# A change to a kernel

A Trainium2 kernel in raw Bass. Each change is traced through the code before it is run; then its result is given, and at the end why.

## The inputs

From the reference program:

~~~python
kernel_name = 'mk_xattn_ffn_d1_seqx_r8_4cdfe2'
~~~

The reference program's inputs, by name, type and shape:

~~~text
x: float32 [8, 128, 128]
ctx_1024: float32 [8, 128, 128]
L0_xattn_igate_w: float32 [8, 384]
L0_xattn_igate_b: float32 [8]
L0_xattn_fgate_w: float32 [8, 384]
L0_xattn_fgate_b: float32 [8]
L0_xattn_ln_scale: float32 [128]
L0_ffn_expert_tokens: float32 [8, 128]
L0_ffn_W1: float32 [8, 128, 512]
L0_ffn_b1: float32 [8, 512]
L0_ffn_W2: float32 [8, 512, 512]
L0_ffn_b2: float32 [8, 512]
L0_ffn_W3: float32 [8, 512, 128]
L0_ffn_b3: float32 [8, 128]
~~~

## The kernel

This version passes the check below. Parts that the changes do not touch are left out, as marked.

~~~python
from collections import namedtuple
from contextlib import ExitStack
import numpy as np
import concourse.bass as bass
from concourse import mybir
F32 = mybir.dt.float32
F32R = mybir.dt.float32r
BF16 = mybir.dt.bfloat16
F16 = mybir.dt.float16
I32 = mybir.dt.int32
U32 = mybir.dt.uint32
ALU = mybir.AluOpType
ACT = mybir.ActivationFunctionType
AX = mybir.AxisListType
B, S, D = 8, 128, 128
NH = 8
DH = D // NH
BH = B * NH
NE = 8
HID = 512
MC = HID // 128
# ... lines 22 to 24 left out
EPS_LN = 1e-5
NEG = -1e38
MAIN = 320
CHUNKS = 9
GAP = 3 * 128 - MAIN
# ... lines 30 to 37 stand in the diff
ROUNDED = {1: (1, 3), 2: (0, 1, 2)}
LAYER = {1: slice(0, HID), 2: slice(HID, HID + MC * HID), 3: slice(HID + MC * HID, HID + MC * HID + MC * D)}
WCOLS = HID + MC * HID + MC * D
def build(nc, x, ctx, igw, igb, fgw, fgb, lns, et, W1, b1, W2, b2, W3, b3, out):
    es = ExitStack()
    with es:
        def sb(name, shape, dt=F32):
            return es.enter_context(nc.sbuf_tensor(name, shape, dt))
# ... lines 46 to 51 left out
        identf = sb("identf", [128, 128])
# ... lines 53 to 56 left out
        places = sb("places", [128, MAIN])
        iotab = sb("iotab", [128, 128], F16)
        hmask = sb("hmask", [128, NH])
        hpick = sb("hpick", [128, NH // 2])
        minus_half = sb("minus_half", [128, NH])
        tokval = sb("tokval", [128, B])
        padval = sb("padval", [128, NC // 3, 3])
        ebase = sb("ebase", [128, NE])
        zrow = sb("zrow", [128, D])
        ones64 = sb("ones64", [BH, S])
        onecol = sb("onecol", [128, 1])
# ... lines 68 to 77 stand in the diff
        ohk = sb("ohk", [128, B, 2, NE])
        maskb = sb("maskb", [128, B, NE], BF16)
        top = sb("top", [128, B, 8])
        topi = sb("topi", [128, B, 8], U32)
        rank_sb = sb("rank_sb", [128, B // 2, NE])
# ... lines 83 to 100 left out
        def at(name, shape, dt=F32):
            return attn.enter_context(nc.sbuf_tensor(name, shape, dt))
        xs = at("xs", [128, B, D])
        cs_in = at("cs_in", [128, B, D])
        qn = at("qn", [128, B, D])
        qT = at("qT", [128, B, S])
# ... lines 107 to 110 left out
        ve1 = at("ve1", [128, B])
        rs1 = at("rs1", [128, B])
# ... lines 113 to 130 left out
        fgt = gt("fgt", [BH, S])
        nabs = gt("nabs", [BH, S])
        expn = gt("expn", [BH, S])
# ... lines 134 to 139 left out
        hn = qT[:, 0:4, :].rearrange("p (a i) d -> p a i d", i=2)
        hl = qT[:, 4:8, :].rearrange("p (a i) d -> p a i d", i=2)
        mark = ExitStack()
        wq = mark.enter_context(nc.sbuf_tensor("wq", [128, B * (BH * 2 + NH)], F32))
# ... lines 144 to 164 stand in the diff
        xg = sb("xg", [128, 2, 3, D])
        xhi = sb("xhi", [128, MAIN], F32R)
        xlo = sb("xlo", [128, MAIN], F32R)
        g1 = sb("g1", [128, MC, MAIN])
        g1h = sb("g1h", [128, MC, MAIN], F32R)
        g1l = sb("g1l", [128, MC, MAIN], F32R)
        g2 = sb("g2", [128, MC, MAIN])
        g2h = sb("g2h", [128, MC, MAIN], F32R)
        g2l = sb("g2l", [128, MC, MAIN], F32R)
        yT = sb("yT", [128, MAIN])
        ys = sb("ys", [128, 2, 3, D])
# ... lines 176 to 188 stand in the diff
        r_turn r_whi r_wlo r_ids r_bias r_gathered r_xT r_xhi r_xlo r_l1 r_gelu1 r_g1h r_g1l
        r_l2 r_gelu2 r_g2h r_g2l r_l3 r_yT r_y r_ys r_added
# ... lines 191 to 210 left out
            return bank[(2 * b + half) % 3]
        arg_bank = bank[3:5]
# ... lines 213 to 224 stand in the diff
        def chosen(x, b):
            if b < B - 2:
                return qm_flat[:, MAIN * (6 * x + b):MAIN * (6 * x + b + 1)]
            return dec_flat[:, MAIN * (2 * x + b - 6):MAIN * (2 * x + b - 5)]
# ... lines 229 to 233 left out
        def _(sp):
# ... lines 235 to 238 left out
            for i in range(2):
                sp.dma_start(cs_in[:, i * half:(i + 1) * half, :],
                             ctx[i * half:(i + 1) * half].rearrange("b s d -> s b d")).then_inc(ctx_in[i], 16)
            for lo, rows, src in ((0, NE * MC, b1.rearrange("e (m p) -> (e m) p", p=128)),
# ... lines 243 to 249 stand in the diff
                    sp.wait_ge(s.rh_zero, 4)
                    for q in range(3):
                        sp.wait_ge(s.part_done, q + 1)
                        sp.dma_start(RH[3 * NH + q:3 * NH + q + 1, :, :], parts[BH:128, q, :]).then_inc(s.max_in, 16)
                    sp.wait_ge(s.lt_ones, 1)
                    for b in range(1, B):
                        sp.dma_start(LT[0:3 * NH, b, :], parts[NH * b:NH * b + NH, :, :]).then_inc(s.lt1_in if b == 1 else s.lt_in, 16)
                    sp.wait_ge(s.max_in, 16 * 3)
                    sp.wait_ge(s.lt_in, 16 * (B - 2))
                sp.dma_start(wraw[:, e, 0:HID], W1[e]).then_inc(w_in[e], 16)
                sp.dma_start(wraw[:, e, HID:HID + MC * HID].rearrange("p (k n) -> p k n", k=MC),
# ... lines 261 to 274 stand in the diff
            sp.wait_ge(s.added, 48 * NE)
        @block.gpsimd
        def _(pool):
            g = nc.gpsimd
            g.memset(onesb[:], 1.0).then_inc(s.ones_done, 1)
# ... lines 280 to 327 left out
            for i in range(2):
                pool.wait_ge(ctx_in[i], 16)
                g.tensor_copy(v1[:, 4 * i:4 * i + 4, :, 0:DH],
# ... lines 331 to 337 stand in the diff
                   allow_small_or_imprecise_dtypes=True).then_inc(s.iota_done, 1)
            g.iota(iotab[:], pattern=[[1, 128]], base=0, channel_multiplier=0,
                   allow_small_or_imprecise_dtypes=True).then_inc(s.iota_done, 1)
            g.iota(tokval[:], pattern=[[S, B]], base=-2 * T, channel_multiplier=1,
                   allow_small_or_imprecise_dtypes=True).then_inc(s.iota_done, 1)
            g.iota(padval[:], pattern=[[0, NC // 3], [128, 3]], base=-T, channel_multiplier=1,
# ... lines 344 to 363 stand in the diff
                    g.tensor_scalar(ohb[:, 2 * b + n, :], iotab[:], rf[:, b, n:n + 1], None, ALU.is_equal)\
                        .then_inc(s.onehots_pool, 1)
                    g.tensor_scalar(oha[:, 2 * b + n, :], iotab[:, 0:NC], cf[:, b, n:n + 1], tokval[:, b:b + 1],
                                    ALU.is_equal, ALU.mult).then_inc(s.onehots_pool, 1)
            def place_tokens(step):
# ... lines 369 to 381 left out
                else:
# ... lines 383 to 394 left out
                    pool.wait_ge(s.listing_pool, 9)
                    g.tensor_scalar(cf[:, 0:4, :], slf[:, 0:4, :], ROUND, -ROUND, ALU.add, ALU.add)\
                        .then_inc(s.listing_pool, 1)
                    pool.wait_ge(s.listing_pool, 10)
                    g.tensor_scalar(minus_row[:], cf[:, 0:4, :], -128.0, None, ALU.mult).then_inc(s.listing_pool, 1)
# ... lines 400 to 416 stand in the diff
                if e >= 4:
                    pool.wait_ge(s.xT_ps, e - 1)
                for c in range(3):
                    n = min(128, MAIN - 128 * c)
# ... lines 421 to 476 left out
        def _(act):
# ... lines 478 to 495 left out
            for src, ready, dst, done in ((bank[6], s.cT_ps, cT, s.cT_done), (bank[7], s.cT_ps, cT, s.cT_done),
                                          (bank[3], s.qT_ps, qT, s.qT_done), (bank[4], s.qT_ps, qT, s.qT_done)):
                i = 0 if src is bank[6] or src is bank[3] else 1
                act.wait_ge(ready, 4 * i + 4)
                a.activation(dst[:, 4 * i:4 * i + 4, :], src[:].rearrange("p (b t) -> p b t", t=S), ACT.Copy).then_inc(done, 1)
            act.wait_ge(s.hpick_done, 1)
# ... lines 502 to 510 stand in the diff
            act.wait_ge(s.mld_done, 1)
            a.activation(em[:], mld[:], ACT.Exp, scale=-1.0).then_inc(s.em_done, 1)
# ... lines 513 to 519 left out
            def weights_hi(e, layer, pieces=range(MC)):
# ... lines 521 to 524 left out
                done = (s.whi1_done, s.whi2_done, s.whi3_done)[layer - 1]
# ... lines 526 to 528 left out
            def decay(b):
                if b >= 2:
                    act.wait_ge(s.pv_ps, b - 1)
                for half in range(2):
# ... lines 533 to 547 stand in the diff
                act.wait_ge(s.selv_done, b // 2 + 1)
                a.activation(chosen(0, b), places[:], ACT.Abs, bias=selv[:, 0, b:b + 1], scale=-1.0).then_inc(s.sel_abs, 1)
                act.wait_ge(s.sel_abs, b + 1)
                a.activation(chosen(0, b), chosen(0, b), ACT.Relu, bias=1.0, scale=-1.0).then_inc(s.sel0_act, 1)
            NP = B // 2
            weights_hi(0, 1)
# ... lines 554 to 569 stand in the diff
                    select_heads(3)
                elif j == 1:
# ... lines 572 to 588 stand in the diff
                    (s.l1_ps, s.gelu1_done, s.g1l_done, s.g1h_act, g1, g1h, 0),
                    (s.l2_ps, s.gelu2_done, s.g2l_done, s.g2h_act, g2, g2h, 32))[layer - 1]
                for m in ms:
                    bias = smt[:, col + MC * e + m:col + MC * e + m + 1]
# ... lines 593 to 652 left out
            with act.If(most > MAIN):
                with act.Fori(0, NE) as e:
# ... lines 655 to 657 left out
                    for c in range(STEPS):
                        for psd, done, dst, col in ((s.r_l1, s.r_gelu1, g1, 0), (s.r_l2, s.r_gelu2, g2, MC)):
                            act.wait_ge(psd, STEPS * e + c + 1)
                            for m in range(MC):
                                a.activation(dst[:, m, 0:REST], bank[m][:, 0:REST], ACT.Gelu,
                                             bias=rbias[:, col + m:col + m + 1]).then_inc(done, 1)
        @block.vector
        def _(dve):
            v = nc.vector
            for i in range(2):
# ... lines 668 to 673 left out
                dve.wait_ge(s.mv1_done, 4 * i + 4)
                v.tensor_scalar_add(ve1[:, 4 * i:4 * i + 4], mv1[:, 4 * i:4 * i + 4, 1], EPS_LN).then_inc(s.ve1_done, 1)
            for b in range(B):
                if b % 4 == 0:
# ... lines 678 to 683 stand in the diff
                v.tensor_scalar(qm[:, h, 4:8, :], bank[4][:].rearrange("p (b t) -> p b t", t=S), hpick[:, h:h + 1], None,
                                ALU.mult).then_inc(s.qm_dve, 1)
# ... lines 686 to 698 stand in the diff
            dve.wait_ge(s.const_zero, 6)
            v.tensor_tensor_scan(lsum[:], ones64[:], logf[:], 0.0, ALU.mult, ALU.add).then_inc(s.scan_done, 1)
            dve.wait_ge(s.scan_done, 1)
            v.scalar_tensor_tensor(out=um[0:BH, :], in0=pv_bank[0][0:BH, 0:S], scalar=gbias[0:BH, :], in1=lsum[:],
# ... lines 703 to 711 left out
            v.tensor_tensor(um1[:], um[:], parts[:, 0, :], ALU.subtract).then_inc(s.um_done, 1)
            dve.wait_ge(s.um_done, 2)
# ... lines 714 to 724 stand in the diff
            dve.wait_ge(s.emTe_done, 1)
# ... lines 726 to 740 left out
            def normalise(j):
# ... lines 742 to 758 left out
                dve.wait_ge(s.hn_done, j + 1)
                for i in range(2):
                    v.bn_stats(st2[:, p, i, :], hn[:, p, i, :]).then_inc(s.st2_done, 1)
                for i in range(2):
# ... lines 763 to 769 stand in the diff
            def rows_wanted(r):
                if r == 1:
                    rk = rank_sb[:, 2:4, :]
                    dve.wait_ge(s.rank_kept, 1)
                else:
                    rk = rank_cols(r).rearrange("p (i e) -> p i e", e=NE)
                    dve.wait_ge(s.rank_ps, r + 1)
                v.scalar_tensor_tensor(out=selv[:, :, 2 * r:2 * r + 2].rearrange("p x b -> p b x"), in0=rk[:, :, 0:2], scalar=1.0,
                                       in1=maskb[:, 2 * r:2 * r + 2, 0:2], op0=ALU.add, op1=ALU.mult).then_inc(s.selv_done, 1)
            def choose_rows(x, b):
                dve.wait_ge(s.selv_done, b // 2 + 1)
                v.tensor_scalar(chosen(x, b), places[:], selv[:, x, b:b + 1], None, ALU.is_equal).then_inc(s.sel_dve, 1)
            def place_tokens():
                quad = slice(4, 8)
                rk = rank_cols(2, 2).rearrange("p (i e) -> p i e", e=NE)
                dve.wait_ge(s.rank_ps, NP)
                v.tensor_scalar(beyond[:, 1], rk, float(MAIN), float(GAP), ALU.is_ge, ALU.mult).then_inc(s.listing_done, 1)
                dve.wait_ge(s.listing_done, 1)
                v.tensor_tensor(beyond[:, 1], beyond[:, 1], rk, ALU.add).then_inc(s.listing_done, 1)
                dve.wait_ge(s.listing_done, 2)
                v.tensor_tensor(place[:, 1], beyond[:, 1], ebase[:].unsqueeze(1).to_broadcast([128, 4, NE]), ALU.add)\
                    .then_inc(s.listing_done, 1)
                dve.wait_ge(s.listing_done, 3)
                v.tensor_tensor(placed[:, 1], ohk[:, quad, :, :], place[:, 1].unsqueeze(2).to_broadcast([128, 4, 2, NE]),
                                ALU.mult).then_inc(s.listing_done, 1)
                dve.wait_ge(s.listing_done, 4)
                v.tensor_reduce(sl[:, quad, :], placed[:, 1], axis=AX.X, op=ALU.add).then_inc(s.listing_done, 1)
                dve.wait_ge(s.listing_done, 5)
                v.tensor_scalar(slf[:, quad, :], sl[:, quad, :], 1.0 / 128, -63.5 / 128, ALU.mult, ALU.add)\
                    .then_inc(s.listing_done, 1)
                dve.wait_ge(s.listing_done, 6)
                v.tensor_scalar(cf[:, quad, :], slf[:, quad, :], ROUND, -ROUND, ALU.add, ALU.add)\
                    .then_inc(s.listing_done, 1)
                dve.wait_ge(s.listing_done, 7)
                v.scalar_tensor_tensor(out=rf[:, quad, :], in0=cf[:, quad, :], scalar=-128.0, in1=sl[:, quad, :],
                                       op0=ALU.mult, op1=ALU.add).then_inc(s.rf_done, 1)
            def onehots(b):
                dve.wait_ge(s.rf_done, 1)
                for n in range(2):
                    v.tensor_scalar(ohb[:, 2 * b + n, :], iotab[:], rf[:, b, n:n + 1], None, ALU.is_equal)\
# ... lines 810 to 866 stand in the diff
                if j >= 1:
                    normalise(j - 1)
                weigh(2 * j + 1)
                if j == 0:
# ... lines 871 to 890 stand in the diff
                    .then_inc(s.cnt_done, 1)
                dve.wait_ge(s.cnt_done, 1)
                v.tensor_reduce(cntf[:], cnt8[:], axis=AX.X, op=ALU.max).then_inc(s.cnt_done, 1)
# ... lines 894 to 928 left out
            def rows_y(e):
                if e >= 2:
                    dve.wait_ge(s.added, 48 * (e - 1))
                if e == NE - 1:
                    for c in range(3):
                        dve.wait_ge(s.y_ps, e + 1 + c)
                        v.tensor_copy(ys[:, e % 2, c, :], y_bank(e, c)[:, 128 * c:128 * c + D]).then_inc(s.ys_done, 1)
                    return
# ... lines 937 to 944 stand in the diff
                onehots(b)
# ... lines 946 to 1002 left out
        def _(pe):
            t = nc.tensor
            def keep_warm(n, scratch=bank[2]):
                for _ in range(n):
                    t.matmul(scratch[:], onesb[:], onesb[:].unsqueeze(1).to_broadcast([128, 4, 128]), start=True, stop=True)
# ... lines 1008 to 1032 left out
            for b in range(B):
                if b % 4 == 0:
# ... lines 1035 to 1046 stand in the diff
                    pe.wait_ge(s.qm_dve, 4)
                for half in range(2):
                    if 2 * b + half >= 3:
                        pe.wait_ge(s.cw_done, 2 * b + half - 2)
                    rows = slice(64 * half, 64 * half + 64)
                    t.matmul(qk_bank(b, half)[:].rearrange("p (h t) -> p h t", t=S), cT[rows, b, :], qm[rows, :, b, :],
                             start=True, stop=True).then_inc(s.qk_ps, 1)
            def exponents(b):
# ... lines 1055 to 1064 left out
                for half in range(2):
                    if b >= 1:
                        pe.wait_ge(s.dec_done, 2 * b + half - 1)
                    dst = arg_bank[half][:].rearrange("p (h t) -> p h t", t=S)
                    t.matmul(dst, LT[:, b, :], RH[:, NH * b + 4 * half:NH * b + 4 * half + 4, :], start=True, stop=False)
                    t.matmul(dst, identb[:], negb[:].unsqueeze(1).to_broadcast([128, 4, S]), start=False, stop=True)\
                        .then_inc(s.arg_ps, 1)
            def values(b):
                if b % 2 == 0 and b >= 4:
# ... lines 1074 to 1102 stand in the diff
                    pe.wait_ge(s.const_done, 7)
                if j == 2:
                    pe.wait_ge(s.dec_done, 2 * B)
                if j == 3:
# ... lines 1107 to 1118 stand in the diff
                pe.wait_ge(s.rank_kept, 1)
# ... lines 1120 to 1134 stand in the diff
            def lists(b):
                if b == 0:
# ... lines 1137 to 1141 left out
                for n in range(2 * b, 2 * b + 2):
                    last = t.matmul(lists_bank[:, 0:NC], ohb[:, n, :], oha[:, n, :],
                                    start=(n == 0), stop=(n == 2 * B - 1))
                if b == B - 1:
                    last.then_inc(s.lists_ps, 1)
            NP = B // 2
# ... lines 1148 to 1189 stand in the diff
                for c in range(3):
                    n = min(128, MAIN - 128 * c)
                    last = t.transpose(bank[5][:, 128 * c:128 * c + n], xg[0:n, e % 2, c, :], identf[0:n, 0:n])
                last.then_inc(s.xT_ps, 1)
            def product(dst, e, layer, m, ks, ahi, alo, ready=None, k0=0):
                p = e % 2
                n = 3 * k0
                for k in range(k0, ks):
                    if ready is not None:
                        ready(k)
                    for w, act_ in ((whi, ahi), (wlo, ahi), (whi, alo)):
                        last = t.matmul(dst, wcol(w, p, layer, k, m), act_(k), start=(n == 0), stop=(n == 3 * (1 if layer == 1 else MC) - 1))
# ... lines 1202 to 1210 left out
            def layer2(e):
                def ready(k):
# ... lines 1213 to 1313 left out
~~~

## The check

Each version is built for the chip and then run in the instruction-level simulator with its race detector on. The run must end, and the outputs must be finite and agree with the reference within bounds. A version can fail by a data race, a semaphore race, a deadlock, NaN or inf, wrong values, a read of memory that it has not written, or a refusal by the build. The simulator fills memory that was never written with NaN and refuses most reads of bytes that still belong to an earlier tile.

## Change 1, to the kernel above

~~~diff
--- before.py
+++ after.py
@@ -30,8 +30,9 @@
 PLACES = CHUNKS * 128
 RC = 2
 REST = RC * 128
-WARM = {"inputs": 8, "context": 6, "gate weights": 2, "gate scans": 8, "gate rows": 14}
+WARM = {"inputs": 8, "context": 6, "gate weights": 2, "gate rows": 14}
 PAD = 3 * 128
+LN_ORDER = ((0, 0), (1, 0), (0, 1), (1, 1), (0, 2), (1, 2), (0, 3), (1, 3))
 ROUND = 1.5 * 2.0 ** 23
 NC = NE * CHUNKS
 STEPS = (CHUNKS - 3) // RC
@@ -68,10 +69,14 @@
         gw = sb("gw", [48, 128])
         gwt = sb("gwt", [128, 48])
         sm = sb("sm", [72, 128])
-        ets = sb("ets", [NE, D])
-        etsum = sb("etsum", [NE, 1])
+        ets = sb("ets", [NE, 2, D])
+        etsum = sb("etsum", [NE, 2])
+        ett = sb("ett", [128, 2, NE])
+        sx = sb("sx", [128, B, NE])
+        std1 = sb("std1", [128, B])
+        epscol = sb("epscol", [128, 1])
         selv = sb("selv", [128, 2, B])
-        smt = sb("smt", [128, 80])
+        smt = sb("smt", [128, 72])
         gbias = sb("gbias", [128, 1])
         lnsb = sb("lnsb", [128, D])
         b3h = sb("b3h", [128, NE])
@@ -144,21 +149,20 @@
         mark.close()
         st2 = at("st2", [128, 2, 2, 6])
         mv2 = at("mv2", [128, B, 2])
-        ve2 = at("ve2", [128, B])
+        ln2 = at("ln2", [128, B])
         rs2 = at("rs2", [128, B])
         x2 = cs_in
         st3 = at("st3", [128, 2, 2, 6])
         mv3 = at("mv3", [128, B, 2])
-        ve3 = at("ve3", [128, B])
+        ln3 = at("ln3", [128, B])
         rs3 = at("rs3", [128, B])
-        nb3 = at("nb3", [128, B])
         xn = qn
-        x2T = at("x2T", [128, 2, S])
+        hT = at("hT", [128, 2, S])
         qm_flat = qm[:].rearrange("p h b t -> p (h b t)")
         dec_flat = dec[:].rearrange("p i h t -> p (i h t)")
         wc = dec_flat[:, 0:B * (BH * 2 + NH)]
         ohb = at("ohb", [128, 2 * B, 128], F16)
-        oha = at("oha", [128, 2 * B, NC], F16)
+        oha = dec_flat[:, 4 * MAIN:4 * MAIN + B * NC].bitcast(F16).rearrange("p (n c) -> p n c", c=NC)
         attn.close()
         whi.append(sb("whi1", [128, WCOLS], F32R))
         wlo.append(sb("wlo1", [128, WCOLS], F32R))
@@ -176,13 +180,13 @@
         bank = [es.enter_context(nc.psum_tensor(f"bank{i}", [128, 512], F32)) for i in range(8)]
         names = """
         gw_in gw_T gwt_done x_in0 x_in1 ctx_in0 ctx_in1 small_in bias_in w_in0 w_in1 w_in2 w_in3 w_in4 w_in5 w_in6 w_in7
-        ones_done const_zero const_done iota_done ve1_done rs1_done st1_done mv1_done qn_done sm_T smt_done b3h_done et_sum et_done
+        ones_done const_zero const_done iota_done ve1_done rs1_done st1_done mv1_done qn_done sm_T smt_done b3h_done et_done ett_ps ett_done sx_ps sx_done
         qT_ps cT_ps qT_done cT_done wq_zero wpad_done v1_done gates_ps
-        fgt_done nabs_done expn_done softplus_done logf_done scan_done mld_done um_done em_done
+        nabs_done softplus_done logf_done scan_done mld_done um_done em_done
         part_done emT_ps max_in lt0_in lt1_in lt_in emT_done emTe_done delta_done rh_done lt_ones
         hpick_done rh_zero qm_act qm_dve qk_ps arg_ps dec_done cw_done pv_ps den_done hn_done st2_done mv2_done
-        ve2_done rs2_done hl_done x2_done st3_done mv3_done ve3_done rs3_done nb3_done xn_done xnT_ps xnT_done score_ps
-        top_done topi_done oh_done mask_done rank_ps selv_done sel_abs sel0_act sel1_pool sel_dve rank_kept listing_pool listing_done
+        ln_done rs2_done hl_done x2_done st3_done mv3_done rs3_done xn_done xn_last hT_ps hT_done score_ps sum_done
+        top_done topi_done mask_done rank_ps selv_done sel_abs sel0_act sel_pool sel_dve rank_kept listing_pool listing_done
         rf_done onehots_pool onehots_dve lists_ps padterm_done ids_done cnt_done cnti_done
         xn_out x2_out gathered0 gathered1 whi1_done whi2_done whi3_done wlo1_done wlo2_done wlo3_done xT_ps xhi_done xlo_done l1_ps gelu1_done g1h_done
         g1l_done g1h_act g2h_act l2_ps gelu2_done g2h_done g2l_done l3_ps yT_done y_ps ys_done added
@@ -213,12 +217,10 @@
         pv_bank = bank[5:7]
         misc = bank[7]
         lists_bank = bank[5]
-        def xnT_bank(j):
-            return misc if j < B // 2 - 2 else bank[1]
+        def score_bank(j):
+            return misc if j < B // 2 - 2 else bank[1 if j == B // 2 - 2 else 0]
         def y_bank(e, c):
             return bank[6] if e < NE - 1 else bank[c]
-        def score_bank(j):
-            return misc if j < B // 2 - 2 else bank[2 if j == B // 2 - 2 else 0]
         def rank_cols(j, n=1):
             home = misc if j < 2 else bank[4]
             return home[:, 288 + 2 * NE * (j % 2):288 + 2 * NE * (j % 2 + n)]
@@ -243,7 +245,7 @@
                                   (32, NE * MC, b2.rearrange("e (m p) -> (e m) p", p=128)),
                                   (64, NE, b3)):
                 sp.dma_start(sm[lo:lo + rows, :], src).then_inc(s.small_in, 16)
-            sp.dma_start(ets[:], et).then_inc(s.small_in, 16)
+            sp.dma_start(ets[:, 0, :], et).then_inc(s.small_in, 16)
             sp.wait_ge(s.small_in, 16 * 4)
             for e in range(NE):
                 if e == 2:
@@ -261,14 +263,17 @@
                              W2[e].rearrange("(k p) n -> p k n", p=128)).then_inc(w_in[e], 16)
                 sp.dma_start(wraw[:, e, HID + MC * HID:].rearrange("p (k n) -> p k n", k=MC),
                              W3[e].rearrange("(k p) n -> p k n", p=128)).then_inc(w_in[e], 16)
-            sp.wait_ge(s.const_zero, 11)
+            sp.wait_ge(s.const_zero, 12)
             zeros = zrow[:].unsqueeze(1).to_broadcast([128, PAD // 128, D])
             sp.dma_start(xnd[T:T + PAD, :].rearrange("(c p) d -> p c d", p=128), zeros).then_inc(s.xn_out, 16)
             sp.dma_start(out[T:T + PAD, :].rearrange("(c p) d -> p c d", p=128), zeros).then_inc(s.x2_out, 16)
             for b in range(B):
                 sp.wait_ge(s.x2_done, b + 1)
                 sp.dma_start(out[b * S:(b + 1) * S, :], x2[:, b, :]).then_inc(s.x2_out, 16)
-                sp.wait_ge(s.xn_done, b + 1)
+                if b < B - 2:
+                    sp.wait_ge(s.xn_done, b + 1)
+                else:
+                    sp.wait_ge(s.xn_last, b - B + 3)
                 sp.dma_start(xnd[b * S:(b + 1) * S, :], xn[:, b, :]).then_inc(s.xn_out, 16)
             sp.wait_ge(s.x2_out, 16 * (B + 1))
             sp.wait_ge(s.xn_out, 16 * (B + 1))
@@ -331,7 +336,8 @@
                               cs_in[:, 4 * i:4 * i + 4, :].rearrange("p b (h c) -> p b h c", c=DH)).then_inc(s.v1_done, 1)
             g.memset(trib[:], 1.0).then_inc(s.const_zero, 1)
             g.memset(zrow[:], 0.0).then_inc(s.const_zero, 1)
-            pool.wait_ge(s.const_zero, 11)
+            g.memset(epscol[:], EPS_LN).then_inc(s.const_zero, 1)
+            pool.wait_ge(s.const_zero, 12)
             g.affine_select(out=trib[:], in_=trib[:], compare_op=ALU.is_gt, fill=0.0, base=0,
                             pattern=[[1, 128]], channel_multiplier=-1).then_inc(s.const_done, 1)
             g.iota(places[:], pattern=[[1, MAIN]], base=1, channel_multiplier=0,
@@ -344,20 +350,16 @@
                    allow_small_or_imprecise_dtypes=True).then_inc(s.iota_done, 1)
             g.iota(ebase[:], pattern=[[PLACES, NE]], base=0, channel_multiplier=0,
                    allow_small_or_imprecise_dtypes=True).then_inc(s.iota_done, 1)
-            def rsqrt(dst, src, wait, done, j):
-                pool.wait_ge(wait, j + 1)
-                g.tensor_tensor(dst[:, 2 * j:2 * j + 2], src[:, 2 * j:2 * j + 2], minus_half[:, 0:2], ALU.pow)\
-                    .then_inc(done, 1)
-            def negative_mean(j):
+            def norm2(j):
                 pool.wait_ge(s.rs3_done, j + 1)
                 for b in (2 * j, 2 * j + 1):
-                    g.tensor_scalar(nb3[:, b:b + 1], mv3[:, b, 0:1], rs3[:, b:b + 1], -1.0, ALU.mult, ALU.mult)\
-                        .then_inc(s.nb3_done, 1)
-            def choose_rows(b):
+                    g.tensor_scalar(xn[:, b, :], x2[:, b, :], mv3[:, b, 0:1], rs3[:, b:b + 1], ALU.subtract, ALU.mult)\
+                        .then_inc(s.xn_done, 1)
+            def choose_rows(x, b):
                 if b == 0:
                     pool.wait_ge(s.qk_ps, 2 * B)
                 pool.wait_ge(s.selv_done, b // 2 + 1)
-                g.tensor_scalar(chosen(1, b), places[:], selv[:, 1, b:b + 1], None, ALU.is_equal).then_inc(s.sel1_pool, 1)
+                g.tensor_scalar(chosen(x, b), places[:], selv[:, x, b:b + 1], None, ALU.is_equal).then_inc(s.sel_pool, 1)
             def onehots(b):
                 pool.wait_ge(s.listing_pool, 12)
                 for n in range(2):
@@ -400,17 +402,16 @@
                     pool.wait_ge(s.listing_pool, 11)
                     g.tensor_tensor(rf[:, 0:4, :], minus_row[:], sl[:, 0:4, :], ALU.add).then_inc(s.listing_pool, 1)
             NP = B // 2
-            for j in range(NP):
-                rsqrt(rs2, ve2, s.ve2_done, s.rs2_done, j)
-                if j == NP - 2:
-                    choose_rows(0)
-                    choose_rows(1)
-                if j == NP - 1:
-                    place_tokens(1)
-                rsqrt(rs3, ve3, s.ve3_done, s.rs3_done, j)
-                negative_mean(j)
-                if j == NP - 2:
-                    place_tokens(0)
+            norm2(0)
+            norm2(1)
+            choose_rows(1, 0)
+            choose_rows(1, 1)
+            choose_rows(1, 2)
+            choose_rows(1, 3)
+            norm2(2)
+            choose_rows(0, 5)
+            place_tokens(0)
+            place_tokens(1)
             for b in range(4):
                 onehots(b)
             def gather(e):
@@ -502,9 +503,11 @@
             for h in range(NH // 2):
                 a.activation(qm[:, h, 0:4, :], bank[3][:].rearrange("p (b t) -> p b t", t=S), ACT.Copy,
                              scale=hpick[:, h:h + 1]).then_inc(s.qm_act, 1)
-            act.wait_ge(s.nabs_done, 1)
-            a.activation(expn[:], nabs[:], ACT.Exp).then_inc(s.expn_done, 1)
-            act.wait_ge(s.expn_done, 1)
+            act.wait_ge(s.ett_ps, 2)
+            a.activation(ett[:].rearrange("p n e -> p (n e)"), misc[:, 200:216], ACT.Copy).then_inc(s.ett_done, 1)
+            act.wait_ge(s.nabs_done, 2)
+            a.activation(expn[:], nabs[:], ACT.Exp).then_inc(s.softplus_done, 1)
+            act.wait_ge(s.softplus_done, 1)
             a.activation(nabs[:], expn[:], ACT.Ln, bias=onecol[0:BH, :]).then_inc(s.softplus_done, 1)
             act.wait_ge(s.delta_done, 1)
             select_heads(0)
@@ -533,15 +536,17 @@
                     act.wait_ge(s.arg_ps, 2 * b + half + 1)
                     a.activation(dec[:, b % 2, half * 4:half * 4 + 4, :],
                                  arg_bank[half][:].rearrange("p (h t) -> p h t", t=S), ACT.Exp).then_inc(s.dec_done, 1)
-            def keep_x2T(j):
-                act.wait_ge(s.xnT_ps, j + 1)
-                a.activation(x2T[:], xnT_bank(j)[:, 0:2 * S].rearrange("p (i t) -> p i t", t=S), ACT.Copy)\
-                    .then_inc(s.xnT_done, 1)
-            def norm2(j):
-                act.wait_ge(s.nb3_done, 2 * j + 2)
-                for b in (2 * j, 2 * j + 1):
-                    a.activation(xn[:, b, :], x2[:, b, :], ACT.Identity, bias=nb3[:, b:b + 1], scale=rs3[:, b:b + 1])\
-                        .then_inc(s.xn_done, 1)
+            def keep_hT(j):
+                act.wait_ge(s.hT_ps, j + 1)
+                a.activation(hT[:], score_bank(j)[:, 0:2 * S].rearrange("p (i t) -> p i t", t=S), ACT.Copy)\
+                    .then_inc(s.hT_done, 1)
+            def rsqrt(n, j, ready):
+                act.wait_ge(ready, 2 * j + 2)
+                pair = slice(2 * j, 2 * j + 2)
+                mv, ln, rs, done = ((mv2, ln2, rs2, s.rs2_done), (mv3, ln3, rs3, s.rs3_done))[n]
+                a.activation(ln[:, pair], mv[:, pair, 1], ACT.Ln, bias=epscol[:]).then_inc(s.ln_done, 1)
+                act.wait_ge(s.ln_done, LN_ORDER.index((n, j)) + 1)
+                a.activation(rs[:, pair], ln[:, pair], ACT.Exp, scale=-0.5).then_inc(done, 1)
             def choose_rows(b):
                 if b == 0:
                     act.wait_ge(s.qk_ps, 2 * B)
@@ -554,16 +559,22 @@
             weights_hi(0, 2, [0])
             for j in range(NP):
                 decay(2 * j)
-                if j >= 2:
-                    keep_x2T(j - 2)
-                if j == NP - 1:
-                    choose_rows(0)
                 if j == 0:
                     weights_hi(0, 2, [1, 2, 3])
+                    act.wait_ge(s.const_zero, 12)
                 elif j == 1:
                     select_heads(4)
                 elif j == 2:
                     select_heads(6)
+                if j >= 2:
+                    rsqrt(1, j - 2, s.mv3_done)
+                if j == NP - 1:
+                    act.wait_ge(s.rank_ps, 2)
+                    a.activation(rank_sb[:].rearrange("p b e -> p (b e)"), rank_cols(0, 2), ACT.Copy).then_inc(s.rank_kept, 1)
+                if j >= 1:
+                    rsqrt(0, j - 1, s.mv2_done)
+                if j == NP - 1:
+                    choose_rows(0)
                 decay(2 * j + 1)
                 if j == 0:
                     weights_hi(0, 3)
@@ -572,17 +583,16 @@
                     select_heads(5)
                 elif j == 2:
                     select_heads(7)
-                if j >= 2:
-                    norm2(j - 2)
+                if j >= 1:
+                    keep_hT(j - 1)
             choose_rows(1)
-            act.wait_ge(s.rank_ps, 2)
-            a.activation(rank_sb[:].rearrange("p b e -> p (b e)"), rank_cols(0, 2), ACT.Copy).then_inc(s.rank_kept, 1)
-            keep_x2T(NP - 2)
-            norm2(NP - 2)
+            rsqrt(1, NP - 2, s.mv3_done)
             choose_rows(2)
-            keep_x2T(NP - 1)
+            keep_hT(NP - 1)
+            rsqrt(0, NP - 1, s.mv2_done)
             choose_rows(3)
-            norm2(NP - 1)
+            choose_rows(4)
+            rsqrt(1, NP - 1, s.mv3_done)
             a.preload_act_table(ACT.Gelu)
             def gelu(e, layer, ms=range(MC)):
                 psd, done, split, high, dst, dsth, col = (
@@ -678,6 +688,17 @@
                     dve.wait_ge(s.rs1_done, b // 4 + 1)
                 v.tensor_scalar(qn[:, b, :], xs[:, b, :], mv1[:, b, 0:1], rs1[:, b:b + 1], ALU.subtract, ALU.mult)\
                     .then_inc(s.qn_done, 1)
+            dve.wait_ge(s.small_in, 16 * 4)
+            dve.wait_ge(s.bias_in, 48)
+            for n in range(2):
+                if n == 1:
+                    dve.wait_ge(s.et_done, 2)
+                    v.tensor_tensor(ets[:, 1, :], ets[:, 0, :], lnsb[0:NE, :], ALU.mult).then_inc(s.et_done, 1)
+                    dve.wait_ge(s.et_done, 3)
+                v.tensor_reduce(etsum[:, n:n + 1], ets[:, n, :], axis=AX.X, op=ALU.add).then_inc(s.et_done, 1)
+                dve.wait_ge(s.et_done, 3 * n + 1)
+                v.scalar_tensor_tensor(out=ets[:, n, :], in0=etsum[:, n:n + 1].to_broadcast([NE, D]), scalar=-1.0 / D,
+                                       in1=ets[:, n, :], op0=ALU.mult, op1=ALU.add).then_inc(s.et_done, 1)
             dve.wait_ge(s.hpick_done, 1)
             dve.wait_ge(s.qT_done, 2)
             def masked_queries(h):
@@ -686,13 +707,12 @@
             for h in range(NH // 2 - 1):
                 masked_queries(h)
             dve.wait_ge(s.gates_ps, 1)
-            dve.wait_ge(s.bias_in, 48)
-            v.tensor_scalar(fgt[:], pv_bank[0][BH:128, 0:S], gbias[BH:128, :], None, ALU.add).then_inc(s.fgt_done, 1)
-            dve.wait_ge(s.fgt_done, 1)
+            v.tensor_scalar(fgt[:], pv_bank[0][BH:128, 0:S], gbias[BH:128, :], None, ALU.add).then_inc(s.nabs_done, 1)
+            dve.wait_ge(s.nabs_done, 1)
             v.scalar_tensor_tensor(out=nabs[:], in0=fgt[:], scalar=-1.0, in1=fgt[:], op0=ALU.mult, op1=ALU.min)\
                 .then_inc(s.nabs_done, 1)
             masked_queries(NH // 2 - 1)
-            dve.wait_ge(s.softplus_done, 1)
+            dve.wait_ge(s.softplus_done, 2)
             v.scalar_tensor_tensor(out=logf[:], in0=fgt[:], scalar=0.0, in1=nabs[:], op0=ALU.min, op1=ALU.subtract)\
                 .then_inc(s.logf_done, 1)
             dve.wait_ge(s.logf_done, 1)
@@ -714,11 +734,11 @@
             v.tensor_copy(parts[:, 1, :], um1[:]).then_inc(s.part_done, 1)
             dve.wait_ge(s.part_done, 2)
             v.tensor_tensor(parts[:, 2, :], um1[:], parts[:, 1, :], ALU.subtract).then_inc(s.part_done, 1)
-            dve.wait_ge(s.small_in, 16 * 4)
-            v.tensor_reduce(etsum[:], ets[:], axis=AX.X, op=ALU.add).then_inc(s.et_sum, 1)
-            dve.wait_ge(s.et_sum, 1)
-            v.scalar_tensor_tensor(out=ets[:], in0=etsum[:].to_broadcast([NE, D]), scalar=-1.0 / D, in1=ets[:],
-                                   op0=ALU.mult, op1=ALU.add).then_inc(s.et_done, 1)
+            v.tensor_tensor(std1[:], ve1[:], rs1[:], ALU.mult).then_inc(s.sx_done, 1)
+            dve.wait_ge(s.sx_done, 1)
+            dve.wait_ge(s.sx_ps, 1)
+            v.tensor_tensor(sx[:], bank[6][:, 0:B * NE].rearrange("p (b e) -> p b e", e=NE),
+                            std1[:].unsqueeze(2).to_broadcast([128, B, NE]), ALU.mult).then_inc(s.sx_done, 1)
             dve.wait_ge(s.emT_done, 1)
             v.tensor_scalar_add(emTe[:], emT[:], EPS_NORMALIZER).then_inc(s.emTe_done, 1)
             dve.wait_ge(s.iota_done, 5)
@@ -763,7 +783,6 @@
                     dve.wait_ge(s.st2_done, 2 * j + i + 1)
                     v.bn_aggr(mv2[:, 2 * j + i, :], st2[:, p, i, :]).then_inc(s.mv2_done, 1)
                 dve.wait_ge(s.mv2_done, 2 * j + 2)
-                v.tensor_scalar_add(ve2[:, 2 * j:2 * j + 2], mv2[:, 2 * j:2 * j + 2, 1], EPS_LN).then_inc(s.ve2_done, 1)
                 for i in range(2):
                     v.scalar_tensor_tensor(out=hl[:, p, i, :], in0=hn[:, p, i, :], scalar=mv2[:, 2 * j + i, 0:1],
                                            in1=lnsb[:], op0=ALU.subtract, op1=ALU.mult).then_inc(s.hl_done, 1)
@@ -810,57 +829,53 @@
                         .then_inc(s.onehots_dve, 1)
                     v.tensor_scalar(oha[:, 2 * b + n, :], iotab[:, 0:NC], cf[:, b, n:n + 1], tokval[:, b:b + 1],
                                     ALU.is_equal, ALU.mult).then_inc(s.onehots_dve, 1)
-            def residual_and_choose(j, c):
-                res = 0 <= j < NP
-                choose = 0 <= c < NP
+            def residual_and_choose(j):
                 p = j % 2
-                if res:
-                    dve.wait_ge(s.rs2_done, j + 1)
-                    dve.wait_ge(s.hl_done, 2 * j + 2)
-                    for i in range(2):
-                        b = 2 * j + i
-                        v.scalar_tensor_tensor(out=x2[:, b, :], in0=hl[:, p, i, :], scalar=rs2[:, b:b + 1],
-                                               in1=xs[:, b, :], op0=ALU.mult, op1=ALU.add).then_inc(s.x2_done, 1)
-                if choose:
-                    pair = slice(2 * c, 2 * c + 2)
-                    dve.wait_ge(s.score_ps, c + 1)
-                    for i in range(2):
-                        v.max(top[:, 2 * c + i, :], score_bank(c)[:, 256 + 8 * i:264 + 8 * i]).then_inc(s.top_done, 1)
-                if res:
-                    for i in range(2):
-                        dve.wait_ge(s.x2_done, 2 * j + i + 1)
-                        v.bn_stats(st3[:, p, i, :], x2[:, 2 * j + i, :]).then_inc(s.st3_done, 1)
-                if choose:
-                    for i in range(2):
-                        dve.wait_ge(s.top_done, 2 * c + i + 1)
-                        v.max_index(topi[:, 2 * c + i, :], top[:, 2 * c + i, :], score_bank(c)[:, 256 + 8 * i:264 + 8 * i])\
-                            .then_inc(s.topi_done, 1)
-                if res:
-                    for i in range(2):
-                        dve.wait_ge(s.st3_done, 2 * j + i + 1)
-                        v.bn_aggr(mv3[:, 2 * j + i, :], st3[:, p, i, :]).then_inc(s.mv3_done, 1)
-                if choose:
-                    dve.wait_ge(s.topi_done, 2 * c + 2)
-                    v.tensor_tensor(ohk[:, pair, :, :], iotab[:, 0:NE].unsqueeze(1).unsqueeze(1).to_broadcast([128, 2, 2, NE]),
-                                    topi[:, pair, 0:2].unsqueeze(3).to_broadcast([128, 2, 2, NE]),
-                                    ALU.is_equal).then_inc(s.oh_done, 1)
-                if res:
-                    dve.wait_ge(s.mv3_done, 2 * j + 2)
-                    v.tensor_scalar_add(ve3[:, 2 * j:2 * j + 2], mv3[:, 2 * j:2 * j + 2, 1], EPS_LN).then_inc(s.ve3_done, 1)
-                if choose:
-                    dve.wait_ge(s.oh_done, c + 1)
-                    v.tensor_tensor(maskb[:, pair, :], ohk[:, pair, 0, :], ohk[:, pair, 1, :], ALU.add)\
-                        .then_inc(s.mask_done, 1)
+                pair = slice(2 * j, 2 * j + 2)
+                dve.wait_ge(s.rs2_done, j + 1)
+                dve.wait_ge(s.hl_done, 2 * j + 2)
+                for b in (2 * j, 2 * j + 1):
+                    v.scalar_tensor_tensor(out=x2[:, b, :], in0=hl[:, p, b % 2, :], scalar=rs2[:, b:b + 1],
+                                           in1=xs[:, b, :], op0=ALU.mult, op1=ALU.add).then_inc(s.x2_done, 1)
+                dve.wait_ge(s.score_ps, j + 1)
+                for b in (2 * j, 2 * j + 1):
+                    v.scalar_tensor_tensor(out=sx[:, b, :], in0=score_bank(j)[:, 256 + 8 * (b % 2):264 + 8 * (b % 2)],
+                                           scalar=rs2[:, b:b + 1], in1=sx[:, b, :], op0=ALU.mult, op1=ALU.add)\
+                        .then_inc(s.sum_done, 1)
+                for b in (2 * j, 2 * j + 1):
+                    dve.wait_ge(s.sum_done, b + 1)
+                    v.max(top[:, b, :], sx[:, b, :]).then_inc(s.top_done, 1)
+                for b in (2 * j, 2 * j + 1):
+                    dve.wait_ge(s.x2_done, b + 1)
+                    v.bn_stats(st3[:, p, b % 2, :], x2[:, b, :]).then_inc(s.st3_done, 1)
+                for b in (2 * j, 2 * j + 1):
+                    dve.wait_ge(s.top_done, b + 1)
+                    v.max_index(topi[:, b, :], top[:, b, :], sx[:, b, :]).then_inc(s.topi_done, 1)
+                for b in (2 * j, 2 * j + 1):
+                    dve.wait_ge(s.st3_done, b + 1)
+                    v.bn_aggr(mv3[:, b, :], st3[:, p, b % 2, :]).then_inc(s.mv3_done, 1)
+                dve.wait_ge(s.topi_done, 2 * j + 2)
+                v.tensor_tensor(ohk[:, pair, :, :], iotab[:, 0:NE].unsqueeze(1).unsqueeze(1).to_broadcast([128, 2, 2, NE]),
+                                topi[:, pair, 0:2].unsqueeze(3).to_broadcast([128, 2, 2, NE]),
+                                ALU.is_equal).then_inc(s.mask_done, 1)
+                dve.wait_ge(s.mask_done, 2 * j + 1)
+                v.tensor_tensor(maskb[:, pair, :], ohk[:, pair, 0, :], ohk[:, pair, 1, :], ALU.add)\
+                    .then_inc(s.mask_done, 1)
+            def norm2(j):
+                dve.wait_ge(s.rs3_done, j + 1)
+                for b in (2 * j, 2 * j + 1):
+                    v.tensor_scalar(xn[:, b, :], x2[:, b, :], mv3[:, b, 0:1], rs3[:, b:b + 1], ALU.subtract, ALU.mult)\
+                        .then_inc(s.xn_last, 1)
             NP = B // 2
             weights_lo(0, 1)
             weights_lo(0, 2, [0])
             for j in range(NP):
-                if j >= 3:
-                    rows_wanted(j - 3)
                 weigh(2 * j)
+                if j >= 2:
+                    rows_wanted(j - 2)
                 if j == 0:
-                    dve.wait_ge(s.sm_T, 2)
-                    v.tensor_copy(smt[:], misc[:, 128:208]).then_inc(s.smt_done, 1)
+                    dve.wait_ge(s.sm_T, 1)
+                    v.tensor_copy(smt[:], misc[:, 128:200]).then_inc(s.smt_done, 1)
                     dve.wait_ge(s.smt_done, 1)
                     v.tensor_scalar(b3h[:], smt[:, 64:72], 0.5, None, ALU.mult).then_inc(s.b3h_done, 1)
                     weights_lo(0, 2, [1, 2])
@@ -871,20 +886,14 @@
                     weights_lo(0, 2, [3])
                     weights_lo(0, 3)
                 if j >= 1:
-                    residual_and_choose(j - 1, j - 2)
+                    residual_and_choose(j - 1)
             normalise(NP - 1)
-            rows_wanted(NP - 3)
-            residual_and_choose(NP - 1, -1)
-            residual_and_choose(-1, NP - 2)
-            residual_and_choose(-1, NP - 1)
             rows_wanted(NP - 2)
-            choose_rows(0, B - 4)
-            choose_rows(0, B - 3)
+            residual_and_choose(NP - 1)
+            norm2(NP - 1)
             rows_wanted(NP - 1)
             choose_rows(0, B - 2)
             choose_rows(0, B - 1)
-            for b in range(2, 6):
-                choose_rows(1, b)
             def count_tokens():
                 dve.wait_ge(s.rank_ps, NP + 1)
                 v.tensor_reduce(cnt8[:], misc[:, 320:320 + B * NE].rearrange("p (b e) -> p e b", e=NE), axis=AX.X, op=ALU.add)\
@@ -937,8 +946,8 @@
                 dve.wait_ge(s.y_ps, e + 1)
                 v.tensor_copy(ys[:, e % 2, :, :], bank[6][:, 0:384].rearrange("p (c d) -> p c d", d=D)).then_inc(s.ys_done, 1)
             low_x(0)
-            choose_rows(1, B - 2)
-            choose_rows(1, B - 1)
+            for b in range(4, B):
+                choose_rows(1, b)
             place_tokens()
             split_g(0, 1, range(MC))
             for b in range(4, B):
@@ -1035,12 +1044,19 @@
                     pe.wait_ge(s.qT_done, b // 4 + 1)
                 last = gate_logits(wq, qT, b)
             last.then_inc(s.gates_ps, 1)
+            pe.wait_ge(s.et_done, 5)
+            pe.wait_ge(s.cT_done, 2)
+            for n in range(2):
+                t.transpose(misc[:, 200 + NE * n:200 + NE * n + NE], ets[:, n, :], identf[0:NE, 0:NE]).then_inc(s.ett_ps, 1)
+            def scores_x():
+                pe.wait_ge(s.ett_done, 1)
+                for b in range(B):
+                    last = t.matmul(bank[6][:, NE * b:NE * b + NE], qT[:, b, :], ett[:, 0, :], start=True, stop=True)
+                last.then_inc(s.sx_ps, 1)
             def small_transposes():
                 pe.wait_ge(s.small_in, 16 * 4)
                 pe.wait_ge(s.emT_done, 1)
                 t.transpose(misc[:, 128:200], sm[:], identf[0:72, 0:72]).then_inc(s.sm_T, 1)
-                pe.wait_ge(s.et_done, 1)
-                t.transpose(misc[:, 200:208], ets[:], identf[0:NE, 0:NE]).then_inc(s.sm_T, 1)
             def logits(b):
                 pe.wait_ge(s.qm_act, 4)
                 if b >= 4:
@@ -1074,29 +1090,30 @@
                     pe.wait_ge(s.hn_done, b // 2 - 1)
                 if b % 4 == 0:
                     pe.wait_ge(s.v1_done, b // 4 + 2)
+                if b == 2:
+                    pe.wait_ge(s.sx_done, 2)
                 for h in range(NH):
                     pe.wait_ge(s.cw_done, 2 * b + h // 4 + 1)
                     c = (DH + 1) * (NH * (b % 2) + h)
                     last = t.matmul(pv_bank[b // 2 % 2][:, c:c + DH + 1], cw[:, b % 2, h, :], v1[:, b, h, :],
                                     start=True, stop=True)
                 last.then_inc(s.pv_ps, 1)
-            def x2_transpose(j):
-                pe.wait_ge(s.x2_done, 2 * j + 2)
+            def h_transpose(j):
+                pe.wait_ge(s.hn_done, j + 1)
                 if j == 0:
                     pe.wait_ge(s.smt_done, 1)
-                elif j < NP - 2:
-                    pe.wait_ge(s.selv_done, j)
-                if j == NP - 2:
-                    pe.wait_ge(s.cw_done, 2 * B)
-                if j == NP - 1:
-                    pe.wait_ge(s.xnT_done, j)
+                elif j == 1:
+                    pe.wait_ge(s.sum_done, 2)
+                    pe.wait_ge(s.selv_done, 1)
+                else:
+                    pe.wait_ge(s.cw_done, 2 * B - 2 if j == NP - 2 else 2 * B)
                 for i in range(2):
-                    last = t.transpose(xnT_bank(j)[:, i * S:(i + 1) * S], x2[:, 2 * j + i, :], identf[:])
-                last.then_inc(s.xnT_ps, 1)
+                    last = t.transpose(score_bank(j)[:, i * S:(i + 1) * S], hn[:, j % 2, i, :], identf[:])
+                last.then_inc(s.hT_ps, 1)
             def scores(j):
-                pe.wait_ge(s.xnT_done, j + 1)
+                pe.wait_ge(s.hT_done, j + 1)
                 for i in range(2):
-                    last = t.matmul(score_bank(j)[:, 256 + 8 * i:264 + 8 * i], x2T[:, i, :], smt[:, 72:80], start=True, stop=True)
+                    last = t.matmul(score_bank(j)[:, 256 + 8 * i:264 + 8 * i], hT[:, i, :], ett[:, 1, :], start=True, stop=True)
                 last.then_inc(s.score_ps, 1)
             def ranks(j):
                 if j == 0:
@@ -1107,12 +1124,12 @@
                     pe.wait_ge(s.selv_done, 3)
                 rk = rank_cols(j)
                 if j < 2:
-                    pe.wait_ge(s.topi_done, 2 * j + 2)
-                pe.wait_ge(s.mask_done, max(j, 1))
+                    pe.wait_ge(s.sum_done, 2 * j + 2)
+                pe.wait_ge(s.mask_done, 2 * max(j, 1))
                 for b in range(2 * j):
                     t.matmul(rk.rearrange("p (i e) -> p i e", e=NE), onesb[:], maskb[:, b, :].unsqueeze(1).to_broadcast([128, 2, NE]),
                              start=(b == 0), stop=False)
-                pe.wait_ge(s.mask_done, j + 1)
+                pe.wait_ge(s.mask_done, 2 * j + 2)
                 t.matmul(rk, trib[:], maskb[:, 2 * j:2 * j + 2, :].rearrange("p b e -> p (b e)"), start=(j == 0), stop=False)
                 t.matmul(rk[:, NE:2 * NE], onesb[:], maskb[:, 2 * j, :], start=False, stop=True).then_inc(s.rank_ps, 1)
             def counts():
@@ -1120,15 +1137,18 @@
                 t.matmul(misc[:, 320:320 + B * NE], onesb[:], maskb[:].rearrange("p b e -> p (b e)"), start=True, stop=True)\
                     .then_inc(s.rank_ps, 1)
             def gather_rows(x, b):
-                if x == 0 and b < 4:
+                if x == 0 and b < 5:
                     pe.wait_ge(s.sel0_act, b + 1)
-                elif x == 1 and b < 2:
-                    pe.wait_ge(s.sel1_pool, b + 1)
+                elif b < 4 or x == 0 and b == 5:
+                    pe.wait_ge(s.sel_pool, b + 1 if x == 1 else 5)
                 else:
-                    pe.wait_ge(s.sel_dve, b - 3 if x == 0 else b + 3)
+                    pe.wait_ge(s.sel_dve, b - 5 if x == 0 else b - 1)
                 if b == 0:
                     pe.wait_ge(s.hn_done, NP - 1 + x)
-                pe.wait_ge(s.xn_done, b + 1)
+                if b < B - 2:
+                    pe.wait_ge(s.xn_done, b + 1)
+                else:
+                    pe.wait_ge(s.xn_last, b - B + 3)
                 last = t.matmul(x_bank(x)[:, 0:MAIN], xn[:, b, :], chosen(x, b), start=(b == 0), stop=(b == B - 1))
                 if b == B - 1:
                     last.then_inc(s.xT_ps, 1)
@@ -1148,42 +1168,38 @@
             for j in range(NP):
                 logits(2 * j)
                 if j == 0:
-                    keep_warm(WARM["gate scans"])
+                    scores_x()
                     pe.wait_ge(s.em_done, 1)
                     t.transpose(misc[:, 0:BH], em[:], identf[0:BH, 0:BH]).then_inc(s.emT_ps, 1)
                     keep_warm(WARM["gate rows"])
                 exponents(2 * j)
                 if j == 0:
                     small_transposes()
-                if j >= 3:
-                    ranks(j - 3)
+                if j >= 2:
+                    ranks(j - 2)
                 if j >= 1:
                     values(2 * j - 1)
-                if j >= 2:
-                    x2_transpose(j - 2)
                 logits(2 * j + 1)
-                if j >= 2:
-                    scores(j - 2)
                 exponents(2 * j + 1)
+                if j >= 1:
+                    h_transpose(j - 1)
                 values(2 * j)
+                if j >= 1:
+                    scores(j - 1)
+            values(B - 1)
             gather_rows(0, 0)
-            values(B - 1)
-            ranks(NP - 3)
-            x2_transpose(NP - 2)
             gather_rows(0, 1)
-            scores(NP - 2)
-            gather_rows(1, 0)
-            gather_rows(1, 1)
-            x2_transpose(NP - 1)
+            ranks(NP - 2)
+            h_transpose(NP - 1)
             gather_rows(0, 2)
             scores(NP - 1)
-            gather_rows(0, 3)
-            ranks(NP - 2)
+            for b in range(4):
+                gather_rows(1, b)
+            for b in range(3, 6):
+                gather_rows(0, b)
             ranks(NP - 1)
-            for b in range(4, B):
-                gather_rows(0, b)
-            gather_rows(1, 2)
-            gather_rows(1, 3)
+            gather_rows(0, 6)
+            gather_rows(0, 7)
             def x_transpose(e):
                 pe.wait_ge(gathered[e % 2], 48 * (e // 2))
                 pe.wait_ge(s.xlo_done, e)
~~~

### Trace

1. Hunks in order.
 - Constants: "gate scans" dropped, LN_ORDER added.
 - Buffers: ets/etsum doubled; ett, sx, std1, epscol added; smt 72 wide; x2T becomes hT; oha moves into dec.
 - Semaphores: several renamed or merged.
 - score_bank(2) becomes bank 1, and xnT_bank is gone.
 - SP: et DMA, const_zero 12, xn_last.
 - Pool: epscol memset, norm2, choose_rows(x, b), new order.
 - ACT: ett copy, softplus counts, keep_hT, rsqrt, order.
 - DVE: ets centring, std1/sx, residual_and_choose, norm2(3), order.
 - PE: ett transposes, scores_x, h_transpose, scores, ranks waits, gather waits, order.

2. Algebra. Centred et sums to zero, so x·etc = std1·(qn·etc), with std1 = ve1·rs1. For the second term, (hn−mean)·(ln·etc) = hn·centre(ln·etc), which is what `ets[:, 1, :]` holds, then multiplied by rs2. Dropping the positive rs3 and the common mean leaves the top two unchanged. Values agree up to rounding.

3. et_done, all on DVE: reduce 1, centre 2, wait 2, multiply 3, wait 3, reduce 4, wait `3 * n + 1` = 4, centre 5. PE waits 5. ets and lnsb are covered by `small_in` 64 and `bias_in` 48 ahead of the block.

4. ett in misc (bank 7), columns 200:216. Does the bank still hold cT? PE waits `cT_done` 2, which ACT raises after reading banks 6 and 7. ACT waits `ett_ps` 2. PE's next misc write is the em transpose, after `em_done`, which ACT raises after that copy. No overlap.

5. scores_x: bank 6 is free by the same cT_done. qT[:, 0:8] was awaited in the gate loop. hn/hl alias qT; could normalise(0) overwrite it during the matmuls? DVE waits `sx_ps` 1 before the loop. The next bank 6 writer is values(2), which waits `sx_done` 2. std1 is covered by sx_done 1; rs1 by rs1_done on DVE, behind which ve1 also stands.

6. residual_and_choose(0) reads sx with no DVE wait for sx_done 2; stale read? It waits `score_ps` 1. PE loop 1 runs h_transpose(0), values(2), scores(0); values(2) waits sx_done 2 ahead of scores(0). TensorE matmuls complete in program order, as the Trainium skill's TensorE page states, so the chain orders it.

7. rsqrt. ACT call order: j=1 (0,0); j=2 (1,0),(0,1); j=3 (1,1),(0,2); then (1,2),(0,3),(1,3). That equals LN_ORDER, so each ln_done wait meets its own increment. epscol is const_zero 12, awaited at j=0. The softplus and nabs counts, 1 then 2, have one incrementing engine each.

8. Misc in the loop. h_transpose(0) writes 0:256 after `smt_done` 1; the sm reader is finished and emT was read before small_transposes. scores(0) waits hT_done 1. ranks(0) at j=2 waits sum_done 2, so DVE has left the bank. h_transpose(1) waits sum_done 2 and selv_done 1 (rows_wanted(0) has read rank 0). ranks(1) at j=3 waits sum_done 4. ACT copies 288:320 at rank_ps 2; counts waits `rank_kept`. No bank collision.

9. Late banks. logits uses (2b+half)%3: bank 1 last holds index 13, and h_transpose(2) waits cw_done 14. Bank 0 last holds index 15, with wait 16. Rank columns for j ≥ 2 sit in bank 4 behind dec_done 16, and j=3 waits selv_done 3.

10. hT has one slot. keep_hT(j) waits hT_ps j+1, issued on PE after scores(j−1); in-order completion frees it. hn[p] is rewritten by normalise(j+2), after residual(j) met score_ps j+1.

11. mask_done now counts two per pair: ohk gives 2j+1, maskb 2j+2. ranks waits `2 * max(j, 1)`, then 2j+2: j=0 waits 2, j=3 waits 6 and 8. Correct. rows_wanted's maskb is reached through rank_ps.

12. Choices. sel0_act 1..5 from ACT b=0..4. Pool: (1,0..3) give 1..4, (0,5) gives 5; gather_rows waits b+1 or 5. DVE: (0,6),(0,7) give 1,2 and (1,4..7) give 3..6; the waits b−5 and b−1 match. qm reuse is behind qk_ps 16, DVE's through rank_ps. xn_done reaches 6 from Pool, xn_last 2 from DVE, matching SP's and PE's waits.

13. Deadlock at j=3? ACT: decay(6), rsqrt(1,1) on mv3_done 4 (DVE loop 2), rank copy on ranks(1), rsqrt(0,2) on normalise(2). DVE: weigh(6), rows_wanted(1) on rank_kept, normalise(2) on values(5), which PE issues after ranks(1). ranks(1) needs mask_done 4 from loop 2. No cycle. Tail: PE values(7), gathers (0,0),(0,1), ranks(2) on mask_done 6, h_transpose(3), gather (0,2), scores(3). ACT has choose 2 before keep_hT(3); choose 4 needs selv_done 3 from rows_wanted(2), which needs only ranks(2). DVE norm2(3) needs rs3_done 4, after choose 4. Pool's (0,5) needs selv_done 3 too. It drains.

14. oha: dec_flat 1280 to 1280+576 = 1856 of 2048; as F16 1152 = 16·72. chosen uses dec up to 1280, so it is disjoint. The range lies in dec[1], read by weigh(7). Pool writes oha after choose_rows(0, 5), i.e. selv_done 3, rank_ps 3, after PE's values(7) met cw_done 16. Ordered. DVE's own onehots come later on that engine, behind its wait for `rank_ps` NP in place_tokens.

15. Could buffers laid over attn after `attn.close()` hit dec before lists reads oha? split_g(0,1) runs before DVE's onehots. The dec allocation and the writers of these buffers are left out, so its offset cannot be formed; no printed line shows an overlap.

16. Legality: each new VectorE operation takes at most one PSUM input (score bank or bank 6); Pool's norm2 uses SBUF only; in0/in1 start at partition 0. Left-out users of removed names cannot be checked.

17. Every printed count and bank hand-over closes. Riskiest is oha inside dec; the weigh side closes by `pe.wait_ge(s.cw_done, 2 * b + h // 4 + 1)` in values(7) ahead of ranks(2), while the later overlay stays unseen. Forecast: the version should pass, with a race on dec as the leading alternative.

Verdict before the run: it passes the check (chance of passing: 72 in 100).

### Result

The version passed the check. It also gave the right result on a Trainium2 chip.

## Why change 1 passed

A near version failed with a data race:

~~~text
PsumBankConflict: PSUM bank conflict (core 0): DVE READ(bank7) and the earlier PE WRITE(bank7) both use PSUM bank 7, partitions 0-31, and nothing orders them: the earlier instruction is PE instruction #62 and engine DVE is only synchronized with PE instructions through #61.
Prior Instruction I-2117 :  PE Matmult wait:S[em_done]>=1 out=[dt.float32@bank7_set:[[512, 128], [1, 64]]] in=[dt.float32@identf_set:[[128, 64], [1, 64]], dt.float32@em_set:[[128, 64], [1, 128]]] start_tensor_calc=True stop_tensor_calc=True is_transpose=True tile_size=(64, 128) tile_position=(0, 0)  update:S[emT_ps]++1
[cut]
~~~

From that version to this one (the hunks that bear on the fault; 3 others are left out):

~~~diff
--- before.py
+++ after.py
@@ -735,5 +738,5 @@
             dve.wait_ge(s.sx_done, 1)
             dve.wait_ge(s.sx_ps, 1)
-            v.tensor_tensor(sx[:], misc[:, 384:384 + B * NE].rearrange("p (b e) -> p b e", e=NE),
+            v.tensor_tensor(sx[:], bank[6][:, 0:B * NE].rearrange("p (b e) -> p b e", e=NE),
                             std1[:].unsqueeze(2).to_broadcast([128, B, NE]), ALU.mult).then_inc(s.sx_done, 1)
             dve.wait_ge(s.emT_done, 1)
@@ -1049,5 +1052,5 @@
                 pe.wait_ge(s.ett_done, 1)
                 for b in range(B):
-                    last = t.matmul(misc[:, 384 + NE * b:384 + NE * b + NE], qT[:, b, :], ett[:, 0, :], start=True, stop=True)
+                    last = t.matmul(bank[6][:, NE * b:NE * b + NE], qT[:, b, :], ett[:, 0, :], start=True, stop=True)
                 last.then_inc(s.sx_ps, 1)
             def small_transposes():
@@ -1088,4 +1091,6 @@
                 if b % 4 == 0:
                     pe.wait_ge(s.v1_done, b // 4 + 2)
+                if b == 2:
+                    pe.wait_ge(s.sx_done, 2)
                 for h in range(NH):
                     pe.wait_ge(s.cw_done, 2 * b + h // 4 + 1)
~~~

The easiest place to break is the early product of `scores_x`, which VectorE reads while TensorE goes on. In the near version it was written to `misc[:, 384 + NE * b:384 + NE * b + NE]`, in bank 7, and VectorE read it there after `sx_ps`. PE's next write to that bank is the transpose of `em` into `misc[:, 0:BH]`, which waits only on `em_done`. ScalarE raises that without regard to the `sx` read, so different columns of one bank could be used at once. The message names that PE write, by its `S[em_done]>=1` and `em_set`, as #62, and a DVE read ordered only through #61. The read is likely the `sx` multiply and #61 the last `scores_x` matmul.

The deciding rule is the message's: the pair shares bank 7, partitions 0-31, unordered. The Trainium skill's PSUM page agrees that bank and quadrant count, not address.

This version puts the product in `bank[6][:, NE * b:NE * b + NE]`. Its earlier readers are finished by `pe.wait_ge(s.cT_done, 2)`. The next printed writer of bank 6 is `values(2)`, which now waits `pe.wait_ge(s.sx_done, 2)`, raised by the VectorE read. Bank 7 then has no `sx` read left to collide with the transpose.

The trace in hindsight. Step 5 decided it: bank 6 is free by `cT_done`, and `values(2)` waits `sx_done` 2. Step 4 added that the next misc write is the `em` transpose, though it did not note what a bank 7 read would meet there. Step 8 closed the later bank 7 hand-overs, with `sum_done` 2 and 4 before `ranks(0)` and `ranks(1)`. Step 17 ranked `oha` inside `dec` as riskiest, while the near run broke at the `scores_x` bank. Steps 15 and 16 left matters open on left-out lines: the overlay of later buffers on `dec`, and users of removed names. The passing run met no failure from either; the hidden offsets remain unprinted.

To carry over. When a new matmul result is placed in a shared PSUM bank, find the next TensorE write to that bank and quadrant after the last one that the reader waits for, at whatever columns, and check that it waits, directly or through a chain of waits, for the other engine's read of the result.
